# A change to a kernel

A Trainium2 kernel in raw Bass. Each change is traced through the code before it is run; then its result is given, and at the end why.

## The inputs

From the reference program:

~~~python
kernel_name = 'mk_seq_postln_d2_jaxref_r8_f1d74d'
~~~

The reference program's inputs, by name, type and shape:

~~~text
L0_attn_hidden_states: float32 [2, 2048, 128]
L0_attn_conv_w: float32 [128, 4]
L0_attn_Wq: float32 [128, 64]
L0_attn_Wk: float32 [128, 64]
L0_attn_Wv: float32 [128, 128]
L0_attn_Wb: float32 [128, 4]
L0_attn_Wg: float32 [128, 128]
L0_attn_norm_w: float32 [32]
L0_attn_Wo: float32 [128, 128]
L0_ffn_gate_w: float32 [128, 8]
L0_ffn_w1: float32 [8, 128, 512]
L0_ffn_b1: float32 [8, 512]
L0_ffn_w2: float32 [8, 512, 128]
L0_ffn_b2: float32 [8, 128]
L1_attn_wq_w: float32 [128, 128]
L1_attn_wq_b: float32 [128]
L1_attn_wk_w: float32 [128, 128]
L1_attn_wk_b: float32 [128]
L1_attn_wv_w: float32 [128, 128]
L1_attn_wv_b: float32 [128]
L1_attn_wo_w: float32 [128, 128]
L1_attn_wo_b: float32 [128]
L1_ffn_Wr: float32 [128, 8]
L1_ffn_br: float32 [8]
L1_ffn_W1: float32 [8, 128, 256]
L1_ffn_W3: float32 [8, 128, 256]
L1_ffn_W2: float32 [8, 256, 128]
~~~

## The kernel

This version passes the check below. Parts that the changes do not touch are left out, as marked.

~~~python
from contextlib import ExitStack
import concourse.bass as bass
from concourse import mybir
F32 = mybir.dt.float32
U32 = mybir.dt.uint32
I32 = mybir.dt.int32
ALU = mybir.AluOpType
ACT = mybir.ActivationFunctionType
AX = mybir.AxisListType
P = 128
B, L, D = 2, 2048, 128
BLOCKS = B * L // P
PER = BLOCKS // B
H, DK, DV = 4, 16, 32
QK = H * DK
CH = 32
SUB = 16
NC = P // CH
KC = 3
WID = 2 * QK + 2 * D + H
RW = DV + DK
E = 8
EPS = 1e-5
def spread(ap, n):
    return ap.unsqueeze(len(ap.shape)).broadcast_to([*ap.shape, n])
# ... lines 26 to 41 left out
GROUPS = B * PER // 4
QKW = 2 * QK
MAGIC = 1597463007.0
def blocks_of(g):
    n = (g % B) * PER + 4 * (g // B)
    return slice(n, n + 4)
# ... lines 48 to 50 left out
    at = (g % B) * L + (g // B) * 512
# ... lines 52 to 74 left out
def stage_project(nc, io, sb):
    with ExitStack() as st:
        def tmp(name, shp):
            return st.enter_context(nc.sbuf_tensor(name, shp, F32))
        def sem(name):
            return take(nc, name)
        def bank(name, shp):
            return st.enter_context(nc.psum_tensor(name, shp, F32))
        x, vk, kq, kqT, gk, gateT, mb, ident = (sb[n] for n in ("r", "vk", "kq", "kqT", "gk", "gateT", "mb", "ident"))
        mask_s, eye, ones_h = sb["mask_s"], sb["eye"], sb["ones_h"]
        xT = tmp("xT", [D, B, KC + L])
# ... lines 86 to 99 left out
        wT, b_q, b_k, b_v, b_o, tri, of_j, of_jd, b_qj, S = (sb["l_" + n] for n in (
            "wT", "b_q", "b_k", "b_v", "b_o", "tri", "of_j", "of_jd", "b_qj", "S"))
        n = H * SUB * SUB
        A, T = (sb["spare"][:, i * n:(i + 1) * n].rearrange("p (i h j) -> p i h j", h=H, j=SUB) for i in range(2))
        prod, w_raw = sb["spare"][:, 2 * n:2 * n + H * 64], sb["spare"][:, 3 * n:3 * n + 4 * D].rearrange("p (i d) -> p i d", d=D)
        vk_now, kq_now, gk_now, tinv = sb["vk_now"], sb["kq_now"], sb["gk_now"], sb["tinv"]
        l_in, l_const, l_masks, l_ps = sem("l_in"), sem("l_const"), sem("l_masks"), sem("l_ps")
        a_in, t_set, i_step, t_stored, back, now_in = (sem(n) for n in ("a_in", "t_set", "i_step", "t_stored", "back", "now_in"))
# ... lines 108 to 408 left out
NH, LC = 16, 64
DH = D // NH
HALF = PER // 2 * P
def half_of(dram, b, u):
    at = b * L + u * HALF
# ... lines 414 to 416 left out
def clear_inverse(pool, T, done):
    flat = T[:, :, :, :].rearrange("p j h i -> p (j h i)")
# ... lines 419 to 434 left out
def stage_delta(nc, io, sb, a_stored, first_back, router, router_in, o_in, gated, squared):
    with ExitStack() as st:
        def tmp(name, shp):
            return st.enter_context(nc.sbuf_tensor(name, shp, F32))
        def sem(name):
            return take(nc, name)
        def bank(name, shp):
            return st.enter_context(nc.psum_tensor(name, shp, F32))
        vk, kq, kqT, gk, mb, tinv, oT = (sb[n] for n in ("vk", "kq", "kqT", "gk", "mb", "tinv", "oT"))
# ... lines 444 to 450 left out
        S = tmp("S", [P, NC, B, DV])
        psY = bank("d_psY", [P, 2, 512])
        psC, psS, psO = bank("d_psC", [P, NC, 512]), bank("d_psS", [P, B, DV]), bank("d_psO", [P, B, P])
        vk_in, kq_in, gk_in, y_ps, y_sb, z_ps, z_sb, w_ps, uw_done, c_ps, on_done, qe_done, s_ps, s_sb, o_ps, const = (
            sem(n) for n in ("vk_in", "kq_in", "gk_in", "y_ps", "y_sb", "z_ps", "z_sb", "w_ps", "uw_done", "c_ps", "on_done",
                             "qe_done", "s_ps", "s_sb", "o_ps", "d_const"))
        passed, ones_set = sem("passed"), sem("ones_set")
# ... lines 458 to 460 left out
        a_in, t_set, i_step, t_stored, back = (sem(n) for n in ("j_a_in", "j_t_set", "j_step", "j_t_stored", "j_back"))
# ... lines 462 to 480 left out
        with nc.Block() as block:
# ... lines 482 to 517 left out
            def _(pool):
                pool.wait_ge(first_back, 16 * B)
                for t in range(PER):
                    if t == PER // 2:
                        pool.wait_ge(back, 16 * B)
                    for i, used in ((0, y_ps), (1, w_ps)):
                        if t:
                            pool.wait_ge(used, t)
                        for b in range(B):
                            n = t + b * PER
                            ins = pool.tensor_tensor(tb[i][:, b], tinv[:, n].rearrange("p (h i) -> p h i", h=H).unsqueeze(2).broadcast_to([P, H, 2, SUB]),
# ... lines 529 to 559 left out
            def _(pe):
# ... lines 561 to 573 left out
                def across(t, start):
# ... lines 575 to 578 left out
                    for bh in IN_TURN:
                        for c in range(NC):
                            at = key(place(c, bh % H))
# ... lines 582 to 588 left out
                def per_chunk(t, b):
# ... lines 590 to 592 left out
                    for h in range(H):
                        bh, at = b * H + h, seat(b * H + h)
# ... lines 595 to 598 left out
                    for h in range(H):
                        bh, at = b * H + h, seat(b * H + h)
# ... lines 601 to 604 left out
                    for h in range(H):
                        bh, at = b * H + h, seat(b * H + h)
# ... lines 607 to 710 left out
def stage_close_delta(nc, io, sb, w, v, router, w_in, v_in, gated, squared):
    with ExitStack() as st:
        def tmp(name, shp):
            return st.enter_context(nc.sbuf_tensor(name, shp, F32))
        def sem(name):
            return take(nc, name)
        def bank(name, shp):
            return st.enter_context(nc.psum_tensor(name, shp, F32))
        oT, gateT, r, ident, x = (sb[n] for n in ("oT", "gateT", "r", "ident", "x"))
        wo, nw, pick, lift, eps, logits = (sb[n] for n in ("wo", "nw", "pick", "lift", "eps", "logits"))
        wn = tmp("c_wn", [H * DV, D])
        xs = [tmp(f"c_xs{i}", [P, 512]) for i in range(2)]
        rs = tmp("c_rs", [P, GROUPS // 2, P])
        stats = tmp("c_stats", [P, GROUPS, 4, 6])
        mean, gap, m2, ve, sd, rstd, shift = (tmp(f"c_{n}", [P, GROUPS, 4]) for n in ("mean", "gap", "m2", "ve", "sd", "rstd", "shift"))
        psB, psO, psT = ([bank(f"c_ps{n}{i}", [P, 512]) for i in range(2)] for n in ("B", "O", "T"))
        psL, psM = bank("c_psL", [P, B, PER, E]), bank("c_psM", [P, GROUPS // 2, P])
        m_ps, m_root, m_inv, b_ps, scaled, o_ps, r_done, wn_done = (sem(f"c_{n}") for n in (
            "m_ps", "m_root", "m_inv", "b_ps", "scaled", "o_ps", "r_done", "wn_done"))
        s_step, ve_done, rooted, stat_done, n_done, t_ps, t_sb, l_ps = (sem(f"c_{n}") for n in (
# ... lines 731 to 736 left out
        with nc.Block() as block:
# ... lines 738 to 753 left out
            def _(act):
# ... lines 755 to 764 left out
                def normalise(g):
                    act.wait_ge(stat_done, [i for i, (lo, hi) in enumerate(SETS) if lo <= g < hi][0] + 1)
                    for k in range(4):
                        n = blocks_of(g).start + k
                        ins = act.activation(x[:, n], r[:, n], ACT.Identity, scale=rstd[:, g, k:k + 1], bias=shift[:, g, k:k + 1])
# ... lines 770 to 848 left out
            def _(dve):
# ... lines 850 to 853 left out
                def scale(g):
# ... lines 855 to 861 left out
                def tally(g):
                    dve.wait_ge(r_done, g + 1)
                    for k in range(4):
                        ins = nc.vector.bn_stats(stats[:, g, k], r[:, blocks_of(g).start + k])
# ... lines 866 to 921 left out
TILES = (B * L + E * (P - 1)) // P
def stage_single(nc, io, sb, tag, w_in, wa, wb, b2):
    F = io["L0_ffn_w1"].shape[2]
    NF = F // P
    PACK = 8
# ... lines 927 to 929 left out
    with ExitStack() as st:
        def tmp(name, shp, dt=F32):
            return st.enter_context(nc.sbuf_tensor(f"{tag}_{name}", shp, dt))
        def sem(name):
            return take(nc, f"{tag}_{name}")
        def bank(name, shp):
            return st.enter_context(nc.psum_tensor(f"{tag}_{name}", shp, F32))
        lg, xe, ident, slot_of = sb["logits"], sb["xe"], sb["ident"], sb["slot"]
# ... lines 938 to 940 left out
        before, ones = tmp("before", [P, P], F16), tmp("ones", [P, P], F16)
        tri = tmp("tri", [BLOCKS, BLOCKS + 1])
# ... lines 943 to 954 left out
        xT = [tmp(f"xT{i}", [D, P]) for i in range(2)]
# ... lines 956 to 959 left out
        stats, mv = tmp("stats", [P, TILES, 6]), tmp("mv", [P, TILES, 2])
# ... lines 961 to 963 left out
        psX, psR, psC = bank("psX", [P, 512]), bank("psR", [P, 512]), bank("psC", [P, 512])
        const, step, exped, weighed, selected, counted, upto_done, placed, split, hot, hot_col, found, decoded, numbered, packed, read, stored = (sem(n) for n in (
            "const", "step", "exped", "weighed", "selected", "counted", "upto_done", "placed", "split", "hot", "hot_col", "found", "decoded", "numbered", "packed",
            "read", "stored"))
        b1_in, b1_ps, b1_done, y_done, var, spread_of, rooted = (sem(n) for n in ("b1_in", "b1_ps", "b1_done", "y_done", "var", "spread_of", "rooted"))
        up_in = [sem(f"up_in{i}") for i in range(WDEEP)]
        row_in = [sem(f"row_in{i}") for i in range(ROWS)]
        x_ps, x_sb, h_ps, h_done, y_ps, z_done, n_done, sent = (sem(n) for n in (
            "x_ps", "x_sb", "h_ps", "h_done", "y_ps", "z_done", "n_done", "sent"))
        x_dram, outs = io["xe_dram"], io["outs0"].rearrange("(n p) d -> p n d", p=P)
        def every(ap, n):
            return ap.unsqueeze(1).broadcast_to([ap.shape[0], n, ap.shape[1]])
        def expert(eng, g):
            at = eng.value_load(words[0:1, g // PACK:g // PACK + 1], min_val=0, max_val=2 ** 24 - 1) if g % PACK == 0 else expert.word[eng]
            expert.word[eng] = at
            return (at >> (3 * (g % PACK))) & (E - 1)
        expert.word = {}
        ps_place = psH[0][:, 0:2].rearrange("p k l -> p (k l)")
        ps_count, ps_total, ps_words, ps_found = psX[0:BLOCKS, 0:E], psC[:, 0:E], psR[0:1, 256:256 + WORDS], psR[:, 0:TILES]
        with nc.Block() as block:
# ... lines 984 to 989 stand in the diff
                sp.wait_ge(w_in, 16 * 3)
                sp.wait_ge(read, 1)
                for g in range(TILES + LAG):
                    if g < TILES:
# ... lines 994 to 1004 left out
            def _(pool):
# ... lines 1006 to 1014 left out
                pool.memset(tri[:, :], 1.0)
                pool.memset(xe[:, :, D + 1:XW], 0.0)
# ... lines 1017 to 1020 left out
                pool.affine_select(out=tri[:, :], in_=tri[:, :], compare_op=ALU.is_ge, fill=0.0, base=-1, pattern=[[1, BLOCKS + 1]],
# ... lines 1022 to 1026 left out
                for vw in sb["l_vw"]:
                    pool.memset(vw[:, :, :, :], 0.0)
                pool.wait_ge(split, 2)
                for c in range(BLOCKS // CUT):
                    n = slice(c * CUT, c * CUT + CUT)
                    pool.tensor_tensor(at_col[:, n], is_col[:, n], spread(code[:, n], TILES), ALU.mult).then_inc(hot_col, 1)
                pool.wait_ge(decoded, 1)
                pool.wait_ge(stored, 16)
                def gather(g):
                    if g >= LEAD:
                        pool.wait_ge(x_ps, g - LEAD + 1)
                    if g >= ROWS:
                        pool.wait_ge(z_done, g - ROWS + 1)
                    pool.indirect_dma_start(out=row[g % ROWS][:, :], out_offset=None, in_=x_dram,
                                            in_offset=bass.IndirectOffsetOnAxis(ap=read_at[:, g:g + 1], axis=0)).then_inc(row_in[g % ROWS], 16)
                def root(g):
                    pool.wait_ge(var, g + 1)
                    pool.tensor_scalar(ve[:, g:g + 1], mv[:, g, 1:2], EPS, None, ALU.add).then_inc(spread_of, 1)
                    pool.wait_ge(spread_of, g + 1)
                    pool.tensor_tensor(rs[:, g:g + 1], ve[:, g:g + 1], power[:, :], ALU.pow).then_inc(rooted, 1)
                for g in range(TILES + ROWS):
                    if g < TILES:
                        gather(g)
                    if g >= ROWS:
                        root(g - ROWS)
                for i in range(ROWS):
# ... lines 1053 to 1059 stand in the diff
                for e in range(E):
                    mm = nc.tensor.matmul(ps_count[:, e:e + 1], sel[:, :, e], ones[:, 0:1], start=True, stop=True)
                mm.then_inc(counted, 1)
                nc.tensor.matmul(ps_place, before[:, :], sel[:, :, :].rearrange("p n e -> p (n e)"), start=True, stop=False)
                pe.wait_ge(upto_done, 1)
# ... lines 1065 to 1075 left out
                def x_up(g):
# ... lines 1077 to 1079 left out
                    nc.tensor.transpose(psX[:, 0:P], row[g % ROWS][:, 0:D], ident[:, :]).then_inc(x_ps, 1)
                def up(g):
# ... lines 1082 to 1085 left out
                    for f in range(NF):
                        mm = nc.tensor.matmul(psH[g % 3][:, f], up_w[g % WDEEP][:, f * P:(f + 1) * P], xT[g % 2][:, :], start=True, stop=True)
                    mm.then_inc(h_ps, 1)
                def down(g, who):
# ... lines 1090 to 1095 left out
                    mm.then_inc(y_ps, 1)
# ... lines 1097 to 1109 left out
            def _(act):
# ... lines 1111 to 1113 left out
                act.activation(b1[:, :], psY[0][:, 0:E * NF], ACT.Copy).then_inc(b1_done, 1)
                def copy_x(g):
# ... lines 1116 to 1118 left out
                    act.activation(xT[g % 2][:, :], psX[:, 0:P], ACT.Copy).then_inc(x_sb, 1)
# ... lines 1120 to 1135 left out
            def _(dve):
# ... lines 1137 to 1145 left out
                v.tensor_tensor(ex[:, :, :], lg[:, :, :], spread(top[:, :], E), ALU.subtract).then_inc(exped, 1)
# ... lines 1147 to 1149 left out
                v.tensor_tensor(sel[:, :, :], every(rank[:, :], BLOCKS), spread(key[:, :], E), ALU.is_equal).then_inc(selected, 1)
                dve.wait_ge(exped, 2)
                link(v.tensor_reduce(den[:, :], ex[:, :, :], AX.X, ALU.add))
                v.reciprocal(xe[:, :, D], den[:, :]).then_inc(weighed, 1)
                dve.wait_ge(counted, 1)
                v.tensor_tensor(upto[:, :, :], every(ps_count, BLOCKS + 1), spread(tri[:, :], E), ALU.mult).then_inc(upto_done, 1)
# ... lines 1156 to 1170 left out
                v.tensor_tensor(is_col[:, :, :], every(col_no[:, :], BLOCKS), spread(col_h[:, :], TILES), ALU.is_equal).then_inc(split, 1)
                for c in range(BLOCKS // CUT):
                    n = slice(c * CUT, c * CUT + CUT)
                    v.tensor_tensor(at_pos[:, n], every(pos_no[:, :], CUT), spread(pos_h[:, n], P), ALU.is_equal).then_inc(hot, 1)
# ... lines 1175 to 1182 left out
                def add(g):
                    who, rw = expert(dve, g), row[g % ROWS]
                    dve.wait_ge(y_ps, g + 1)
                    if g:
                        dve.wait_ge(z_done, g)
                    v.tensor_tensor(y[:, :], psY[g % 2][:, 0:D], b2[:, bass.ds(who, 1)].rearrange("p a d -> p (a d)"), ALU.add).then_inc(y_done, 1)
                    dve.wait_ge(y_done, g + 1)
                    v.scalar_tensor_tensor(z[:, g], y[:, :], rw[:, D:D + 1], rw[:, 0:D], ALU.mult, ALU.add).then_inc(z_done, 1)
                    dve.wait_ge(z_done, g + 1)
                    link(v.bn_stats(stats[:, g], z[:, g]))
                    v.bn_aggr(mv[:, g], stats[:, g]).then_inc(var, 1)
                def normalise(g):
                    dve.wait_ge(rooted, g + 1)
                    v.tensor_scalar(z[:, g], z[:, g], mv[:, g, 0:1], rs[:, g:g + 1], ALU.subtract, ALU.mult).then_inc(n_done, 1)
# ... lines 1197 to 1199 left out
                    if g < TILES:
                        add(g)
                    if g >= 2:
                        normalise(g - 2)
def stage_attend(nc, io, sb, router, br_in):
# ... lines 1205 to 1210 stand in the diff
            return st.enter_context(nc.sbuf_tensor(f"l_{name}", shp, F32))
        def sem(name):
            return take(nc, f"l_{name}")
# ... lines 1214 to 1222 stand in the diff
        kT = [tmp(f"kT{i}", [D, 4, P]) for i in range(2)]
        kt = [tmp(f"kt{i}", [P, 4, D]) for i in range(2)]
        A = [t.rearrange("p (r k j l) -> p r k j l", r=R, k=2, j=NJ) for t in rooms[2:4]]
# ... lines 1226 to 1242 stand in the diff
            at = g // B % 2
            if c == 0:
                return S[:, g % B, 1 - at, 3, 1]
            return S[:, g % B, at, (c - 1) // 2, (c - 1) % 2]
        def half(ch):
            return slice(ch * C, (ch + 1) * C)
        def quad(r):
            return slice(32 * r, 32 * r + 32)
        with nc.Block() as block:
            @block.sync
            def _(sp):
                sp.dma_start(sb["br1"][:, :], io["L1_ffn_br"].rearrange("(a e) -> a e", a=1).broadcast_to([P, E])).then_inc(br_in, 16)
                sp.wait_ge(br_in, 16)
            @block.gpsimd
            def _(pool):
                def gather(g):
                    for n in range(blocks_of(g).start, blocks_of(g).stop):
                        pool.indirect_dma_start(out=xe[:, n, 0:D], out_offset=None, in_=io["outs0"],
                                                in_offset=bass.IndirectOffsetOnAxis(ap=slot[:, n:n + 1], axis=0)).then_inc(row_in[g], 16)
                def add_bias(g):
# ... lines 1263 to 1268 stand in the diff
                        add_bias(g - 2)
                add_bias(G - 2)
# ... lines 1271 to 1276 stand in the diff
                        pe.wait_ge(v_sb, g)
                    for k in range(4):
                        mm = nc.tensor.transpose(psR[0][:, k], xe[:, blocks_of(g).start + k, 0:D], ident[:, :])
                    mm.then_inc(x_ps, 1)
                def queries(g):
                    pe.wait_ge(x_sb, g + 1)
                    nc.tensor.matmul(flat(psR[0][:, :, :]), wT[:, 0], flat(xT[:, :, :]), start=True, stop=True).then_inc(q_ps, 1)
                def keys(g):
                    pe.wait_ge(q_half, g + 1)
                    nc.tensor.matmul(flat(psR[0][:, :, :]), wT[:, 1], flat(xT[:, :, :]), start=True, stop=True).then_inc(k_ps, 1)
                def turn_keys(g):
                    pe.wait_ge(k_sb, g + 1)
                    if g >= 2:
                        pe.wait_ge(z_done, g - 1)
                    elif g:
                        pe.wait_ge(d_sb, g)
                    for k in range(4):
                        mm = nc.tensor.transpose(psR[1][:, k], kT[g % 2][:, k], ident[:, :])
                    mm.then_inc(kt_ps, 1)
# ... lines 1296 to 1302 stand in the diff
                    if pair == 0:
                        pe.wait_ge(q_half, g + 1)
                        pe.wait_ge(k_sb, g + 1)
                    if n:
                        pe.wait_ge(a_sb, R * n)
                    for k in range(2):
                        for r in range(R):
                            for ch in range(2):
                                c = 4 * pair + 2 * k + ch
                                mm = nc.tensor.matmul(psA[r][half(ch), k], kT[g % 2][quad(r), 2 * pair + k, half(ch)],
                                                      qm[g % 2][quad(r), c].rearrange("p j l -> p (j l)"), start=True, stop=True)
                            if k:
                                mm.then_inc(a_ps, 1)
                def deltas(g):
                    pe.wait_ge(kt_sb, g + 1)
                    pe.wait_ge(v_sb, g + 1)
                    for k in range(4):
                        for n, rows in enumerate((half(0), slice(0, P))):
                            for r in range(R):
                                mm = nc.tensor.matmul(psR[1][quad(r), k, 32 * n:32 * n + 32], kt[g % 2][rows, k, quad(r)],
                                                      vw[g % 2][rows, k, 1 + NJ * r:1 + NJ * r + NJ, 0:DH], start=True, stop=True)
                    mm.then_inc(d_ps, 1)
                def attend(g, k):
# ... lines 1326 to 1331 stand in the diff
                            nc.tensor.matmul(psO[quad(r), ch, half(k)], state_of(g, 2 * k + ch)[quad(r)], qT[g % 3][quad(r), 2 * k + ch],
                                             start=(k == 0), stop=False, skip_group_check=True)
                    if k % 2 == 0:
                        pe.wait_ge(a_sb, UNITS * g + R * pair + R)
                    for j in range(NJ):
                        for r in range(R):
                            for ch in range(2):
                                at = 4 * DH * (1 + NJ * r + j) - DH * j
                                mm = nc.tensor.matmul(psO[quad(r), ch, half(k)],
                                                      vw[g % 2][half(ch), k].rearrange("p h c -> p (h c)")[:, at:at + 4 * DH],
                                                      A[pair][half(ch), r, k % 2, j], start=False, stop=(j == NJ - 1), skip_group_check=True)
                    if k % 2:
                        mm.then_inc(o_ps, 1)
# ... lines 1345 to 1374 stand in the diff
                        turn_x(g + 1)
                    if back:
                        attend(g - 1, 2)
                    if ahead:
                        queries(g + 1)
                    if now:
                        deltas(g)
                    if back:
# ... lines 1383 to 1397 stand in the diff
                    if ahead:
                        values(g + 1)
                        turn_keys(g + 1)
            @block.scalar
            def _(act):
                def copy_x(g):
                    act.wait_ge(x_ps, g + 1)
                    act.activation(flat(xT[:, :, :]), flat(psR[0][:, :, :]), ACT.Copy).then_inc(x_sb, 1)
                def copy_q(g):
                    act.wait_ge(q_ps, g + 1)
                    if g >= 3:
                        act.wait_ge(o_ps, 2 * (g - 2))
                    act.activation(qT[g % 3][:, :, :].rearrange("p c l -> p (c l)"), flat(psR[0][:, :, :]), ACT.Identity, bias=b_q[:, 0:1])
                    if g >= 2:
                        act.wait_ge(a_ps, UNITS * (g - 1))
                    for j in range(NJ):
                        ins = act.activation(qm[g % 2][:, :, j], psR[0][:, :, :].rearrange("p k (c l) -> p (k c) l", l=C), ACT.Identity,
                                             scale=of_j[:, j:j + 1], bias=b_qj[:, j:j + 1])
                    ins.then_inc(q_half, 1)
                def copy_k(g):
                    act.wait_ge(k_ps, g + 1)
                    act.activation(flat(kT[g % 2][:, :, :]), flat(psR[0][:, :, :]), ACT.Identity, bias=b_k[:, 0:1]).then_inc(k_sb, 1)
                def copy_kt(g):
                    act.wait_ge(kt_ps, g + 1)
                    act.activation(flat(kt[g % 2][:, :, :]), flat(psR[1][:, :, :]), ACT.Copy).then_inc(kt_sb, 1)
                def copy_out(g):
                    act.wait_ge(o_ps, 2 * g + 2)
                    act.activation(oT[:, :, :, :].rearrange("p k c l -> p c k l"), psO[:, :, 0:4 * C].rearrange("p c (k l) -> p c k l", k=4),
                                   ACT.Copy).then_inc(o_sb, 1)
                def root(g):
                    act.wait_ge(var, g + 1)
                    act.activation(sd[:, :], ve[:, :], ACT.Sqrt).then_inc(rooted, 1)
                def normalise(g):
# ... lines 1431 to 1440 stand in the diff
                copy_kt(0)
                for g in range(G + 2):
                    if g + 1 < G:
                        copy_x(g + 1)
                    if g >= 2:
                        normalise(g - 2)
                    if g + 1 < G:
# ... lines 1448 to 1455 stand in the diff
                    if 1 <= g <= G:
                        root(g - 1)
            @block.vector
            def _(dve):
                v = nc.vector
                def mask_scores(g, pair):
                    n = R * (2 * g + pair)
                    if g:
                        dve.wait_ge(o_ps, 2 * g + pair - 1)
                    for r in range(R):
                        dve.wait_ge(a_ps, n + r + 1)
                        v.tensor_tensor(A[pair][:, r].rearrange("p k j l -> p (k j) l"), psA[r][:, :, :].rearrange("p k (j l) -> p (k j) l", l=C),
                                        tri[:, :].unsqueeze(1).broadcast_to([P, 2 * NJ, C]), ALU.mult).then_inc(a_sb, 1)
                def keep_deltas(g):
                    dve.wait_ge(d_ps, g + 1)
                    if g:
                        dve.wait_ge(s_sb, 4 * g)
                    v.tensor_tensor(dS[:, :, :, :], psR[1][:, :, 0:2 * NJ * DH].rearrange("p k (n e) -> p k n e", n=2),
                                    of_jd[:, :].unsqueeze(1).unsqueeze(1).broadcast_to([P, 4, 2, NJ * DH]), ALU.mult).then_inc(d_sb, 1)
                def add_states(g):
                    for k in range(4):
                        if k:
                            dve.wait_ge(s_sb, 4 * g + k)
                        else:
                            dve.wait_ge(d_sb, g + 1)
                        v.tensor_tensor(S[:, g % B, g // B % 2, k], dS[:, k], state_of(g, 2 * k).unsqueeze(1).broadcast_to([P, 2, NJ * DH]),
# ... lines 1482 to 1499 stand in the diff
                        ins = v.bn_aggr(mv[:, k], stats[:, k])
                    ins.then_inc(stat, 1)
                    dve.wait_ge(stat, 2 * g + 2)
                    v.tensor_scalar(ve[:, :], mv[:, :, 1], EPS, None, ALU.add).then_inc(var, 1)
                def invert_root(g):
                    dve.wait_ge(rooted, g + 1)
# ... lines 1506 to 1514 stand in the diff
                    if far:
                        invert_root(g - 2)
                    if now:
                        mask_scores(g, 0)
# ... lines 1519 to 1526 stand in the diff
                        copy_v(g + 1)
                    if 1 <= g <= G:
                        statistics(g - 1)
def stage_chain(nc, io, sb, tag, v_in, br_in, wac, wb):
# ... lines 1531 to 1540 left out
    with ExitStack() as st:
        def tmp(name, shp, dt=F32):
            return st.enter_context(nc.sbuf_tensor(f"{tag}_{name}", shp, dt))
        def sem(name):
            return take(nc, f"{tag}_{name}")
        def sems(name, n=2):
            return [sem(f"{name}{i}") for i in range(n)]
        def bank(name, shp):
            return st.enter_context(nc.psum_tensor(f"{tag}_{name}", shp, F32))
        lg, xe, ident = sb["logits"], sb["xe"], sb["ident"]
# ... lines 1551 to 1555 left out
        gates = xe[:, :, D:D + E]
# ... lines 1557 to 1560 left out
        before, ones = tmp("before", [P, P], F16), tmp("ones", [P, P], F16)
        tri = tmp("tri", [BLOCKS, BLOCKS + 1])
# ... lines 1563 to 1575 left out
        xT = sb["spare"][:, 0:B * L + P].rearrange("p (t l) -> p t l", l=P)
        pre, hT = [tmp(f"pre{i}", [P, NF, P]) for i in range(2)], [tmp(f"hT{i}", [P, NF, P]) for i in range(DEEP)]
        up_w = [tmp(f"up_w{i}", [D, 2 * F]) for i in range(WDEEP)]
        stats, mv = tmp("stats", [P, BLOCKS, 6]), tmp("mv", [P, BLOCKS, 2])
        power, ve, rs, shift = tmp("power", [P, 1]), *(tmp(n, [P, BLOCKS]) for n in ("ve", "rs", "shift"))
        psH = [bank(f"psH{i}", [P, UPS, P]) for i in range(3)]
        psY = [bank(f"psY{i}", [P, 512]) for i in range(3)]
        psX, psR = bank("psX", [P, 512]), bank("psR", [P, 512])
        const, step, exped, owned, recip, g_step, weighed, stored = (sem(n) for n in (
# ... lines 1585 to 1588 left out
        x_ps, x_sb, h_ps, silu, h_done, y_ps, z_done, var, rooted, shifted, n_done, sent = (sem(n) for n in (
# ... lines 1590 to 1608 left out
        with nc.Block() as block:
# ... lines 1610 to 1625 left out
            def _(pool):
                pool.iota(rank[:, :], pattern=[[-1, E]], base=E, channel_multiplier=0, allow_small_or_imprecise_dtypes=True)
                at = 0
# ... lines 1629 to 1652 left out
                held, at = holds[:, :, :].rearrange("p e q -> p (e q)"), 0
# ... lines 1654 to 1693 left out
                at = 0
# ... lines 1695 to 1792 left out
            def _(dve):
# ... lines 1794 to 1832 left out
                for i in range(2):
                    n = slice(i * BLOCKS // 2, (i + 1) * BLOCKS // 2)
                    ins = v.tensor_tensor(picked[:, n], every(first[:, :], BLOCKS // 2), halves_of[i], ALU.add)
# ... lines 1836 to 1868 left out
                def add(i, at, t):
                    z = row[:, bass.ds(t, 1)][:, 0, 0:D]
                    dve.wait_ge(y_ps, i + 1)
                    if i:
                        dve.wait_ge(z_done, i)
                    v.scalar_tensor_tensor(z, psY[i % 3][:, 0:D], flat_row[:, bass.ds(t * XW + at + D, 1)], z, ALU.mult, ALU.add).then_inc(z_done, 1)
                def statistics(t):
                    dve.wait_ge(z_done, done_by(t))
                    link(v.bn_stats(stats[:, t], row[:, t, 0:D]))
                    v.bn_aggr(mv[:, t], stats[:, t]).then_inc(var, 1)
# ... lines 1879 to 1893 left out
def build(nc, io):
# ... lines 1895 to 1897 left out
    with ExitStack() as ctx:
        def keep(name, shp):
            return ctx.enter_context(nc.sbuf_tensor(name, shp, F32))
        sb = {"ident": keep("ident", [P, P]), "r": keep("r", [P, BLOCKS, D])}
# ... lines 1902 to 1904 left out
        for n, shp in (("wT", [D, 4, D]), ("b_q", [D, 1]), ("b_k", [D, 1]), ("b_v", [P, D]), ("b_o", [P, D]), ("tri", [P, LC]), ("of_j", [P, 4]),
                       ("of_jd", [P, 4 * DH]), ("b_qj", [P, 4]), ("S", [P, B, 2, 4, 2, 4 * DH])):
            sb["l_" + n] = keep("l_" + n, shp)
        sb["oT"], sb["gateT"] = sb["spare"][:, 0:B * L].rearrange("p (b l) -> p b l", b=B), sb["spare"][:, B * L:2 * B * L]
# ... lines 1909 to 1911 left out
        router = [keep(f"router{i}", [D, E]) for i in range(2)]
        with ExitStack() as steps:
            def step(name, shp):
                return steps.enter_context(nc.sbuf_tensor(name, shp, F32))
# ... lines 1916 to 1922 left out
            stage_delta(nc, io, sb, *made, router, router_in, o_in, gated, squared)
        F0, F1 = io["L0_ffn_w1"].shape[2], io["L1_ffn_W1"].shape[2]
        w = {"wa": keep("wa", [D, E, F0]), "wb": keep("wb", [P, E * (F0 // P), D]), "b2": keep("b2", [P, E, D])}
        v = {"wac": keep("wac", [D, E, 2 * F1]), "wb": keep("vb", [P, E * (F1 // P), D])}
        sb["xe"], sb["logits"] = keep("xe", [P, BLOCKS, XW]), keep("logits", [P, BLOCKS, E])
        sb["x"], sb["br1"] = sb["xe"][:, :, 0:D], keep("br1", [P, E])
        sb["slot"] = ctx.enter_context(nc.sbuf_tensor("slot", [P, BLOCKS], U32))
        w_in, v_in = (take(nc, n) for n in ("m_w_in", "m_v_in"))
# ... lines 1931 to 1936 stand in the diff
            br_in = take(nc, "br_in")
            stage_attend(nc, io, sb, router[1], br_in)
        give_back(nc, (v_in, br_in))
        stage_chain(nc, io, sb, "e1", v_in, br_in, **v)
# ... lines 1941 to 1945 left out
    arrays, io = {}, {}
# ... lines 1947 to 1950 left out
        io[short] = nc.dram_tensor(f"in_{name}", a.shape, mybir.dt.from_np(a.dtype), kind="ExternalInput").ap()
# ... lines 1952 to 1955 left out
~~~

## The check

Each version is built for the chip and then run in the instruction-level simulator with its race detector on. The run must end, and the outputs must be finite and agree with the reference within bounds. A version can fail by a data race, a semaphore race, a deadlock, NaN or inf, wrong values, a read of memory that it has not written, or a refusal by the build. The simulator fills memory that was never written with NaN and refuses most reads of bytes that still belong to an earlier tile.

## Change 1, to the kernel above

~~~diff
--- before.py
+++ after.py
@@ -984,6 +984,7 @@
             @block.sync
             def _(sp):
                 sp.dma_start(b1_rows[:, :], io["L0_ffn_b1"].rearrange("e (f p) -> (e f) p", p=P)).then_inc(b1_in, 16)
+                sp.dma_start(sb["l_wo_raw"][:, :], io["L1_wo_w"][:, :]).then_inc(b1_in, 16)
                 sp.wait_ge(weighed, 1)
                 sp.wait_ge(const, 2)
                 sp.dma_start(x_dram.rearrange("(n p) c -> p n c", p=P), xe[:, :, :]).then_inc(stored, 16)
@@ -1053,7 +1054,7 @@
                     pool.wait_ge(row_in[i], 16 * ((TILES - 1 - i) // ROWS + 1))
             @block.tensor
             def _(pe):
-                pe.wait_ge(b1_in, 16)
+                pe.wait_ge(b1_in, 32)
                 nc.tensor.transpose(psY[0][:, 0:E * NF], b1_rows[:, :], ident[0:E * NF, 0:E * NF]).then_inc(b1_ps, 1)
                 pe.wait_ge(const, 2 + PACK)
                 pe.wait_ge(selected, 1)
@@ -1205,6 +1206,9 @@
     C, R = LC, 4
     NJ = NH // R
     UNITS = 2 * R
+    DE = D + E
+    def flat(ap):
+        return ap.rearrange("p a d -> p (a d)")
     G = GROUPS
     with ExitStack() as st:
         def tmp(name, shp):
@@ -1214,9 +1218,9 @@
         def bank(name, shp):
             return st.enter_context(nc.psum_tensor(f"l_{name}", shp, F32))
         xe, ident, slot, logits = sb["xe"], sb["ident"], sb["slot"], sb["logits"]
-        wT, b_q, b_k, b_v, b_o, tri, of_j, of_jd, b_qj, vw, S = (sb["l_" + n] for n in (
-            "wT", "b_q", "b_k", "b_v", "b_o", "tri", "of_j", "of_jd", "b_qj", "vw", "S"))
-        xT, xs, z, oT = tmp("xT", [D, 4, P]), tmp("xs", [D, 4, P]), tmp("z", [P, 4, D]), tmp("oT", [D, 4, 2, C])
+        wT, b_q, b_k, b_v, b_o, tri, of_j, of_jd, b_qj, vw, S, wo_raw = (sb["l_" + n] for n in (
+            "wT", "b_q", "b_k", "b_v", "b_o", "tri", "of_j", "of_jd", "b_qj", "vw", "S", "wo_raw"))
+        xT, z, oT = tmp("xT", [D, 4, P]), tmp("z", [P, 4, DE]), tmp("oT", [D, 4, 2, C])
         qT = [tmp(f"qT{i}", [D, 8, C]) for i in range(3)]
         rooms = [sb["spare"][:, i * 4 * 512:(i + 1) * 4 * 512] for i in range(4)]
         qm = [t.rearrange("p (c j l) -> p c j l", c=8, j=NJ) for t in rooms[0:2]]
@@ -1226,17 +1230,20 @@
         dS = tmp("dS", [P, 4, 2, NJ * DH])
         stats, mv, ve, sd, rstd, shift = (tmp(n, shp) for n, shp in (("stats", [P, 4, 6]), ("mv", [P, 4, 2]), ("ve", [P, 4]), ("sd", [P, 4]),
                                                                      ("rstd", [P, 4]), ("shift", [P, 4])))
+        ones_d, rc, b_oT, b_r = tmp("ones_d", [P, P]), tmp("rc", [D, E]), tmp("b_oT", [D, P]), tmp("b_r", [P, E])
+        wv_r, wo_r, zl = tmp("wv_r", [D, DE]), tmp("wo_r", [D, DE]), tmp("zl", [P, 4, E])
         psA = [bank(f"psA{r}", [P, 2, NJ * C]) for r in range(R)]
         psO = bank("psO", [P, 2, 512])
         psR = [bank(f"psR{i}", [P, 4, P]) for i in range(2)]
+        wide_v, wide_y = (flat(psR[i][:, :, :])[:, 0:3 * DE].rearrange("p (k d) -> p k d", k=3) for i in range(2))
+        last_v, last_y = (psO[:, i, 4 * C:4 * C + DE] for i in range(2))
+        ones_set, mean_ps, rc_done, prep_ps, v_wide, prepared = (sem(n) for n in ("ones_set", "mean_ps", "rc_done", "prep_ps", "v_wide", "prepared"))
         row_in = [sem(f"row_in{g}") for g in range(G)]
         x_ps, x_sb, xb_done, q_ps, k_ps, k_sb, kt_ps, kt_sb, v_ps, v_sb = (sem(n) for n in (
             "x_ps", "x_sb", "xb_done", "q_ps", "k_ps", "k_sb", "kt_ps", "kt_sb", "v_ps", "v_sb"))
-        a_ps, a_sb, d_ps, d_sb, s_sb, q_half, o_ps, o_sb, y_ps, z_done, stat, var, rooted, inv, shifted, xn_done, t_ps, t_sb, l_ps, l_sb = (sem(n) for n in (
+        a_ps, a_sb, d_ps, d_sb, s_sb, q_half, o_ps, o_sb, y_ps, z_done, stat, var, rooted, inv, shifted, xn_done, l_sb = (sem(n) for n in (
             "a_ps", "a_sb", "d_ps", "d_sb", "s_sb", "q_half", "o_ps", "o_sb", "y_ps", "z_done", "stat", "var", "rooted", "inv", "shifted", "xn_done",
-            "t_ps", "t_sb", "l_ps", "l_sb"))
-        def flat(ap):
-            return ap.rearrange("p a d -> p (a d)")
+            "l_sb"))
         def xe_of(g):
             return xe[:, blocks_of(g), 0:D]
         def state_of(g, c):
@@ -1263,6 +1270,7 @@
                     pool.wait_ge(row_in[g], 64)
                     pool.wait_ge(x_ps, g + 1)
                     pool.tensor_tensor(xe_of(g), xe_of(g), b_o[:, :].unsqueeze(1).broadcast_to([P, 4, D]), ALU.add).then_inc(xb_done, 1)
+                pool.memset(ones_d[:, :], 1.0 / D).then_inc(ones_set, 1)
                 for g in range(G):
                     gather(g)
                     if g >= 2:
@@ -1271,6 +1279,13 @@
                 add_bias(G - 1)
             @block.tensor
             def _(pe):
+                def prepare():
+                    pe.wait_ge(ones_set, 1)
+                    nc.tensor.matmul(psA[0][:, 0, 0:E], ones_d[:, :], router[:, :], start=True, stop=True).then_inc(mean_ps, 1)
+                    nc.tensor.transpose(psA[1][:, 0, 0:P], b_o[:, :], ident[:, :]).then_inc(mean_ps, 1)
+                    pe.wait_ge(rc_done, 2)
+                    nc.tensor.matmul(psA[2][:, 0, 0:E], wo_raw[:, :], rc[:, :], start=True, stop=True)
+                    nc.tensor.matmul(psA[3][:, 0, 0:E], b_oT[:, :], rc[:, :], start=True, stop=True).then_inc(prep_ps, 1)
                 def turn_x(g):
                     pe.wait_ge(row_in[g], 64)
                     if g:
@@ -1296,7 +1311,7 @@
                 def values(g):
                     pe.wait_ge(k_sb, g + 1)
                     for k in range(4):
-                        mm = nc.tensor.matmul(psR[0][:, k], xT[:, k], wT[:, 2], start=True, stop=True)
+                        mm = nc.tensor.matmul(wide_v[:, k] if k < 3 else last_v, xT[:, k], wv_r[:, :], start=True, stop=True)
                     mm.then_inc(v_ps, 1)
                 def scores(g, pair):
                     n = 2 * g + pair
@@ -1326,6 +1341,10 @@
                     pair = k // 2
                     if k == 0 and g:
                         pe.wait_ge(o_sb, g)
+                    if k == 2 and g == G - 2:
+                        pe.wait_ge(v_sb, G)
+                    if k == 2 and g == G - 1:
+                        pe.wait_ge(z_done, G - 1)
                     pe.wait_ge(s_sb, 4 * g + k + 1)
                     for ch in range(2):
                         for r in range(R):
@@ -1345,30 +1364,19 @@
                 def output(g):
                     pe.wait_ge(o_sb, g + 1)
                     pe.wait_ge(d_sb, min(g + 2, G))
-                    if g:
-                        pe.wait_ge(l_sb, g)
                     for k in range(4):
-                        mm = nc.tensor.matmul(psR[1][:, k], oT[:, k].rearrange("p c l -> p (c l)"), wT[:, 3], start=True, stop=True)
+                        mm = nc.tensor.matmul(wide_y[:, k] if k < 3 else last_y, oT[:, k].rearrange("p c l -> p (c l)"), wo_r[:, :], start=True, stop=True)
                     mm.then_inc(y_ps, 1)
-                def turn_normed(g):
-                    pe.wait_ge(xn_done, 4 * g + 4)
-                    pe.wait_ge(z_done, g + 1)
-                    pe.wait_ge(d_sb, min(g + 3, G))
-                    for k in range(4):
-                        mm = nc.tensor.transpose(psR[1][:, k], xe[:, blocks_of(g).start + k, 0:D], ident[:, :])
-                    mm.then_inc(t_ps, 1)
-                def route(g):
-                    pe.wait_ge(t_sb, g + 1)
-                    for k in range(4):
-                        mm = nc.tensor.matmul(psR[1][:, k, 0:E], xs[:, k], router[:, :], start=True, stop=True)
-                    mm.then_inc(l_ps, 1)
+                prepare()
                 turn_x(0)
                 queries(0)
                 keys(0)
                 turn_keys(0)
+                pe.wait_ge(prepared, 1)
+                pe.wait_ge(v_wide, 1)
                 values(0)
-                for g in range(G + 2):
-                    now, ahead, back, far = g < G, g + 1 < G, 1 <= g <= G, g >= 2
+                for g in range(G + 1):
+                    now, ahead, back = g < G, g + 1 < G, 1 <= g <= G
                     if now:
                         scores(g, 0)
                     if ahead:
@@ -1383,15 +1391,10 @@
                         attend(g - 1, 3)
                     if now:
                         scores(g, 1)
-                    if far:
-                        turn_normed(g - 2)
                     if ahead:
                         keys(g + 1)
                     if now:
                         attend(g, 0)
-                    if far:
-                        route(g - 2)
-                    if now:
                         attend(g, 1)
                     if back:
                         output(g - 1)
@@ -1431,10 +1434,9 @@
                     act.wait_ge(shifted, g + 1)
                     act.wait_ge(xb_done, g + 1)
                     for k in range(4):
-                        act.activation(xe[:, blocks_of(g).start + k, 0:D], z[:, k], ACT.Identity, scale=rstd[:, k:k + 1], bias=shift[:, k:k + 1]).then_inc(xn_done, 1)
-                def copy_normed(g):
-                    act.wait_ge(t_ps, g + 1)
-                    act.activation(flat(xs[:, :, :]), flat(psR[1][:, :, :]), ACT.Copy).then_inc(t_sb, 1)
+                        act.activation(xe[:, blocks_of(g).start + k, 0:D], z[:, k, 0:D], ACT.Identity, scale=rstd[:, k:k + 1], bias=shift[:, k:k + 1]).then_inc(xn_done, 1)
+                act.activation(wv_r[:, 0:D], wT[:, 2], ACT.Copy)
+                act.activation(wo_r[:, 0:D], wT[:, 3], ACT.Copy).then_inc(v_wide, 1)
                 copy_x(0)
                 copy_q(0)
                 copy_k(0)
@@ -1448,8 +1450,6 @@
                         copy_q(g + 1)
                     if 1 <= g <= G:
                         copy_out(g - 1)
-                    if g >= 2:
-                        copy_normed(g - 2)
                     if g + 1 < G:
                         copy_k(g + 1)
                         copy_kt(g + 1)
@@ -1482,18 +1482,26 @@
                                         ALU.add).then_inc(s_sb, 1)
                 def copy_v(g):
                     dve.wait_ge(v_ps, g + 1)
-                    v.tensor_tensor(vw[g % 2][:, :, 1:NH + 1, 0:DH], psR[0][:, :, :].rearrange("p k (h d) -> p k h d", d=DH),
-                                    b_v[:, :].rearrange("p (h d) -> p h d", d=DH).unsqueeze(1).broadcast_to([P, 4, NH, DH]), ALU.add).then_inc(v_sb, 1)
+                    by_head, at = b_v[:, :].rearrange("p (h d) -> p h d", d=DH), blocks_of(g).start
+                    v.tensor_tensor(vw[g % 2][:, 0:3, 1:NH + 1, 0:DH], wide_v[:, :, 0:D].rearrange("p k (h d) -> p k h d", d=DH),
+                                    by_head.unsqueeze(1).broadcast_to([P, 3, NH, DH]), ALU.add)
+                    v.tensor_tensor(vw[g % 2][:, 3, 1:NH + 1, 0:DH], last_v[:, 0:D].rearrange("p (h d) -> p h d", d=DH), by_head, ALU.add)
+                    v.tensor_tensor(xe[:, at:at + 3, D:DE], wide_v[:, :, D:DE], b_r[:, :].unsqueeze(1).broadcast_to([P, 3, E]), ALU.add)
+                    v.tensor_tensor(xe[:, at + 3, D:DE], last_v[:, D:DE], b_r[:, :], ALU.add).then_inc(v_sb, 1)
                 def residual(g):
                     dve.wait_ge(y_ps, g + 1)
                     dve.wait_ge(xb_done, g + 1)
                     if g:
                         dve.wait_ge(xn_done, 4 * g)
-                    v.tensor_tensor(z[:, :, :], xe_of(g), psR[1][:, :, :], ALU.add).then_inc(z_done, 1)
+                    if g:
+                        dve.wait_ge(l_sb, g)
+                    at = blocks_of(g).start
+                    v.tensor_tensor(z[:, 0:3], xe[:, at:at + 3, 0:DE], wide_y, ALU.add)
+                    v.tensor_tensor(z[:, 3], xe[:, at + 3, 0:DE], last_y, ALU.add).then_inc(z_done, 1)
                 def statistics(g):
                     dve.wait_ge(z_done, g + 1)
                     for k in range(4):
-                        ins = v.bn_stats(stats[:, k], z[:, k])
+                        ins = v.bn_stats(stats[:, k], z[:, k, 0:D])
                     ins.then_inc(stat, 1)
                     dve.wait_ge(stat, 2 * g + 1)
                     for k in range(4):
@@ -1506,9 +1514,15 @@
                     v.reciprocal(rstd[:, :], sd[:, :]).then_inc(inv, 1)
                     dve.wait_ge(inv, g + 1)
                     v.scalar_tensor_tensor(shift[:, :], mv[:, :, 0], -1.0, rstd[:, :], ALU.mult, ALU.mult).then_inc(shifted, 1)
-                def copy_logits(g):
-                    dve.wait_ge(l_ps, g + 1)
-                    v.tensor_copy(logits[:, blocks_of(g)], psR[1][:, :, 0:E]).then_inc(l_sb, 1)
+                    v.tensor_tensor(logits[:, blocks_of(g)], z[:, :, D:DE], spread(rstd[:, :], E), ALU.mult).then_inc(l_sb, 1)
+                dve.wait_ge(mean_ps, 2)
+                v.tensor_tensor(rc[:, :], router[:, :], psA[0][:, 0, 0:E], ALU.subtract).then_inc(rc_done, 1)
+                v.tensor_copy(b_oT[:, :], psA[1][:, 0, 0:P]).then_inc(rc_done, 1)
+                dve.wait_ge(rc_done, 1)
+                v.tensor_copy(wv_r[:, D:DE], rc[:, :])
+                dve.wait_ge(prep_ps, 1)
+                v.tensor_copy(wo_r[:, D:DE], psA[2][:, 0, 0:E])
+                v.tensor_copy(b_r[:, :], psA[3][:, 0, 0:E]).then_inc(prepared, 1)
                 copy_v(0)
                 for g in range(G + 2):
                     now, far = g < G, g >= 2
@@ -1519,8 +1533,6 @@
                         keep_deltas(g)
                         add_states(g)
                         mask_scores(g, 1)
-                    if far:
-                        copy_logits(g - 2)
                     if 1 <= g <= G:
                         residual(g - 1)
                     if g + 1 < G:
@@ -1931,6 +1943,7 @@
         stage_close_delta(nc, io, sb, w, v, router, w_in, v_in, gated, squared)
         give_back(nc, (w_in, v_in))
         with ExitStack() as att:
+            sb["l_wo_raw"] = att.enter_context(nc.sbuf_tensor("l_wo_raw", [D, D], F32))
             sb["l_vw"] = [att.enter_context(nc.sbuf_tensor(f"l_vw{i}", [P, 4, NH + 1, 4 * DH], F32)) for i in range(2)]
             stage_single(nc, io, sb, "e0", w_in, **w)
             give_back(nc, (v_in,))
~~~

### Trace

1. Hunks in order.
- `stage_single`: a DMA of `L1_wo_w` into `l_wo_raw` on `b1_in`; the PE wait goes from 16 to 32.
- `stage_attend` head: `DE` = 136, `flat` moved up, `xs` dropped, `z` widened to [P,4,136].
- New tiles: `ones_d`, `rc`, `b_oT`, `b_r`, `wv_r`, `wo_r`, `zl`.
- New PSUM views: `wide_v`/`wide_y` (psR[0]/[1], columns 0..407) and `last_v`/`last_y` (psO bank 0/1, columns 256..391).
- Six new semaphores; `t_ps`, `t_sb`, `l_ps` go.
- Pool: a memset of `ones_d`.
- PE: `prepare`, wide `values`/`output`, two waits in `attend`, `turn_normed`/`route` removed, loop G+1.
- ACT: two copies into `wv_r`/`wo_r`, `copy_normed` removed.
- DVE: wide `copy_v`/`residual`, logits in `invert_root`, prologue, `copy_logits` removed.
- `build`: allocates `l_wo_raw`.

2. Does the `wo_raw` load land before use? Two DMAs share `b1_in`, total 32, and PE waits for 32, so neither can be taken for the other. Another wait on `b1_in` at 16 in the left-out lines would be ambiguous; none is printed. `wo_raw` is read in the next stage by PE, which itself passed the wait. The tile belongs to `att`, which spans both stages.

3. Algebra. The old logits were xn @ router, with xn = (z - mean)·rstd. `ones_d` = 1/128, so ones_d.T @ router gives the column means on every partition, and `rc` = router - mean. Then z @ rc = (z - mean(z)) @ router. With z = x + b_o + y: the x part is `xT.T @ wv_r[:, D:DE]` with that slice equal to rc, and xT is taken before the bias, since `add_bias` waits for `x_ps`. `b_r` = b_oT.T @ rc = b_o @ rc. The y part is oT.T @ (wo_raw.T @ rc). This needs `wT[:, 3]` to be the transpose of the raw weight. The name, and the `w_raw` view in `stage_project`, fit; the transposing lines are left out. Scaling by `rstd` finishes it. The values agree up to rounding; a near tie in routing could flip, a small risk.

4. Prologue order. PE waits `ones_set`, writes psA[0] and psA[1], `mean_ps` = 2. DVE waits 2, writes `rc` and `b_oT` (`rc_done` = 2). The copy of `rc` to `wv_r` on DVE follows `dve.wait_ge(rc_done, 1)`, which the first of two in-order increments meets. PE waits 2, writes psA[2] and psA[3]; the second carries `prep_ps`. DVE reads both, `prepared` = 1. PE waits `prepared` and `v_wide` before `values(0)`, hence before `scores(0,0)` overwrites psA. ACT's two copies write columns 0..127, DVE's 128..135: disjoint. `router` is read earlier than before, but no wait in this stage ever guarded it, so its load must have ended in an earlier stage whose lines are left out.

5. Operands. Each DVE operation has at most one PSUM input: `router` with psA[0], `xe` with `wide_y`, `last_v` with `b_v`. PSUM outputs fit a bank: 408 of 512 columns, and 256 + 136 = 392. GpSimd touches only `ones_d`. Matmuls contract over 128 partitions.

6. Do the start=True matmuls into psO destroy an accumulation? In loop g PE issues attend(g,0), attend(g,1), output(g-1), values(g+1), and in loop g+1 attend(g,2). The Trainium skill's PSUM page says such a matmul clears written bits over the whole bank × quadrants but keeps data. At that moment the k = 0 and k = 1 columns are complete. For k = 2 the first state matmul has start=False and meets clear bits at 128..191, so it overwrites, and the later ones add. k = 3 likewise. No open partial sum is lost.

7. Bank collisions on psO, the PSUM page's per bank × quadrant rule. DVE reads `last_v` (bank 0) and `last_y` (bank 1) while PE goes on to attend(g,2), which writes both. What holds PE? In a middle loop g+1, `turn_x(g+2)` comes first and waits `v_sb` g+2, meaning copy_v(g+1) is complete; residual(g-1) precedes it on DVE. In loop G-1 turn_x is skipped, and attend(G-2,2) has `pe.wait_ge(v_sb, G)`. In loop G, attend(G-1,2) has `pe.wait_ge(z_done, G - 1)`, which covers residual(G-2). For g = 0, attend(0,0) waits `s_sb` 1, which follows copy_v(0). Every trip is held.

8. ACT's `copy_out(g)` reads both banks after `o_ps` 2g+2. PE's next psO write, attend(g+1,0), waits `o_sb` g+1; the final output(G-1) waits `o_sb` G. The DVE reads of columns 256 up ended before attend(g,2), so before copy_out(g), and the next values/output follow `o_sb`. No two engines meet.

9. psR[1] with `l_sb` dropped from `output`. output(g-1) waits `d_sb` g+1, so the deltas have been read. The following turn_keys(g+1) waits `z_done` g, so residual(g-1) has read `wide_y`. turn_keys(1) waits `d_sb` 1. Loop G-1 has no turn_keys; the next write is output(G-1), after the `z_done` wait in step 7. psR[0]: `turn_x` waits `v_sb`, as the new `then_inc(v_sb, 1)` sits on the last of four reads.

10. Same-engine reads on DVE. The vector page says a dependent read needs a semaphore. residual(g) reads `xe[..., D:DE]` from copy_v(g): it waits `y_ps` g+1, and PE had waited `v_sb` g+1 in `deltas(g)`, so the chain closes. The logits read of `z` follows `statistics(g)`, which waited `z_done` g+1; `rstd` follows `dve.wait_ge(inv, g + 1)`. Overwriting `z` is held by `l_sb` g and `xn_done` 4g. Gather, bias and normalise touch only columns 0:D of `xe`. The next stage's `gates` occupy D:D+E, so XW reaches 136.

11. Deadlock? residual(g-1) wants `l_sb` g-1, given by invert_root(g-2) earlier in the same trip. attend(G-2,2) wants copy_v(G-1), DVE trip G-2, whose `mask_scores` needs o_ps 2(G-2) from attend(G-3,3), already issued. attend(G-1,2) wants residual(G-2): y_ps G-1 from loop G-1, and xn_done 4(G-2) from normalise(G-3), whose root ran in ACT trip G-2. No cycle. PE's dropped trip G+1 held only turn_normed and route.

12. Space. The attend tiles add 2432 B and drop 2048 B; `l_wo_raw` adds 512 B per partition over both stages. The total cannot be formed from the printed lines. Net three semaphores more; the count is hidden too.

13. Weighing. No fault was found. The riskiest new access is DVE's read of `last_v`/`last_y` in banks that PE's `attend` writes, closed by `turn_x`'s `pe.wait_ge(v_sb, g)` and the two special waits at G-2 and G-1. What remains is unseen space and the unseen layout of `wT`. The forecast is a pass.

Verdict before the run: it passes the check (chance of passing: 85 in 100).

### Result

The version passed the check. It also gave the right result on a Trainium2 chip.

## Why change 1 passed

A near version failed with a data race:

~~~text
PsumBankConflict: PSUM bank conflict (core 0): PE WRITE(l_psO) and the earlier DVE READ(l_psO) both use PSUM bank 4, partitions 0-31, and nothing orders them: the earlier instruction is DVE instruction #781 and engine PE is only synchronized with DVE instructions through #777.
Prior Instruction I-12113 : DVE TensorTensor out=[dt.float32@xe_set+4375:[[4384, 128], [1, 8]]] in=[dt.float32@l_psO_set+384:[[1024, 128], [1, 8]], dt.float32@l_b_r_set:[[8, 128], [1, 8]]] op=AluOpType.add  update:S[l_v_sb]++1
[cut]
~~~

From that version to this one:

~~~diff
--- before.py
+++ after.py
@@ -1342,4 +1342,8 @@
                     if k == 0 and g:
                         pe.wait_ge(o_sb, g)
+                    if k == 2 and g == G - 2:
+                        pe.wait_ge(v_sb, G)
+                    if k == 2 and g == G - 1:
+                        pe.wait_ge(z_done, G - 1)
                     pe.wait_ge(s_sb, 4 * g + k + 1)
                     for ch in range(2):
~~~

The risky place is `last_v` and `last_y`: they sit in columns 256 to 391 of the two `psO` banks, and PE's `attend` writes columns 128 to 255 of the same banks for k = 2 and 3. The PSUM page of the Trainium skill decides it: two engines may not touch one bank and quadrant at once, even at different columns.

With G = 8, `turn_x(g + 1)` in trips 1 to 6 waits for `v_sb` before `attend(g - 1, 2)`, so `copy_v(g)` and the `residual(g - 2)` before it have ended. Trips 7 and 8 issue no `turn_x`. There `pe.wait_ge(v_sb, G)` and `pe.wait_ge(z_done, G - 1)` take its place.

The near version lacks exactly these waits. Its message names a DVE read at `l_psO_set+384`, which is `last_v[:, D:DE]`, updating `l_v_sb`. PE is synchronized only through #777, four before #781. `copy_v` has four instructions, so #777 is likely the last of `residual(5)`, covered by `z_done` 6 in `turn_keys(7)`. The pair is then likely `copy_v(7)` against `attend(6, 2)`. That the second wait alone prevents a conflict on `last_y` is not run.

The trace in hindsight. The forecast was right. Step 7 decided it: it asked what holds PE on every trip and found the two waits whose absence makes the near version fail. The recounts agree: 2432 B added and 2048 B dropped, six semaphores for three, columns 408 and 392 of 512. Steps 2, 3, 4 and 12 rested partly on left-out lines: other `b1_in` waits, the layout of `wT[:, 3]`, the load of `router`, and total space. The passing build and the right values settle the space and the layout; the clean race check and the chip run leave no sign of trouble in the other two.

To carry over. When a matmul output moves into spare columns of a PSUM bank that another accumulation uses, check for each trip which wait orders the other engine's read before the next write to that bank, and above all in the last trips, where a guarded helper such as `turn_x` is no longer issued.
